# Moving the first level of the ScalarE bank sum from a GpSimd add to an accumulating DMA, with a re-staggered reduction tree, a deeper product ring and relocated start-up staging

A Trainium2 kernel in raw Bass, reviewed for correctness before it was run.

## The reference

~~~python
import numpy as np
import jax
import jax.numpy as jnp
def _softmax(x, axis=-1):
    return jax.nn.softmax(x, axis=axis)
def _gelu(x):
    return jax.nn.gelu(x, approximate=True)
def _silu(x):
    return jax.nn.silu(x)
def _sigmoid(x):
    return jax.nn.sigmoid(x)
def _layernorm(x, axis=-1, eps=1e-05):
    m = jnp.mean(x, axis=axis, keepdims=True)
    v = jnp.var(x, axis=axis, keepdims=True)
    return (x - m) / jnp.sqrt(v + eps)
def _scatter_add(tgt, idx, src, axis=0):
    return tgt.at[idx].add(src)
def _segment_sum(src, seg, n):
    return jax.ops.segment_sum(src, seg, n)
kernel_name = 'mk_dlrm_tower_d1_rec_r8_c0af91'
def setup_inputs(seed: int=0):
    np.random.seed(seed)
    _w = jnp.asarray
    def _rec_inputs():
        import jax
        import jax.numpy as jnp
        _tk = jax.random.key(seed)
        dense_ctx = jax.random.normal(jax.random.fold_in(_tk, 190), (1024, 16), jnp.float32)
        ids = jnp.stack([jax.random.randint(jax.random.fold_in(_tk, 200 + f), (1024,), 0, v, jnp.int32) for f, v in enumerate([1000, 12500, 1250, 12500, 12500, 125000, 1250, 1000, 1000, 1250, 12500, 1000, 125000, 1000, 12500, 1000, 12500, 12500, 12500, 1000, 125000, 1250, 12500, 12500, 125000, 1250, 12500, 12500, 125000, 125000, 12500, 1000, 1250, 1250, 12500, 12500, 12500, 1250, 12500])], axis=1)
        tbl_0 = 0.05 * jax.random.normal(jax.random.fold_in(_tk, 500 + 0), (1000, 16), jnp.float32)
        tbl_1 = 0.05 * jax.random.normal(jax.random.fold_in(_tk, 500 + 1), (12500, 16), jnp.float32)
        tbl_2 = 0.05 * jax.random.normal(jax.random.fold_in(_tk, 500 + 2), (1250, 16), jnp.float32)
        tbl_3 = 0.05 * jax.random.normal(jax.random.fold_in(_tk, 500 + 3), (12500, 16), jnp.float32)
        tbl_4 = 0.05 * jax.random.normal(jax.random.fold_in(_tk, 500 + 4), (12500, 16), jnp.float32)
        tbl_5 = 0.05 * jax.random.normal(jax.random.fold_in(_tk, 500 + 5), (125000, 16), jnp.float32)
        tbl_6 = 0.05 * jax.random.normal(jax.random.fold_in(_tk, 500 + 6), (1250, 16), jnp.float32)
        tbl_7 = 0.05 * jax.random.normal(jax.random.fold_in(_tk, 500 + 7), (1000, 16), jnp.float32)
        tbl_8 = 0.05 * jax.random.normal(jax.random.fold_in(_tk, 500 + 8), (1000, 16), jnp.float32)
        tbl_9 = 0.05 * jax.random.normal(jax.random.fold_in(_tk, 500 + 9), (1250, 16), jnp.float32)
        tbl_10 = 0.05 * jax.random.normal(jax.random.fold_in(_tk, 500 + 10), (12500, 16), jnp.float32)
        tbl_11 = 0.05 * jax.random.normal(jax.random.fold_in(_tk, 500 + 11), (1000, 16), jnp.float32)
        tbl_12 = 0.05 * jax.random.normal(jax.random.fold_in(_tk, 500 + 12), (125000, 16), jnp.float32)
        tbl_13 = 0.05 * jax.random.normal(jax.random.fold_in(_tk, 500 + 13), (1000, 16), jnp.float32)
        tbl_14 = 0.05 * jax.random.normal(jax.random.fold_in(_tk, 500 + 14), (12500, 16), jnp.float32)
        tbl_15 = 0.05 * jax.random.normal(jax.random.fold_in(_tk, 500 + 15), (1000, 16), jnp.float32)
        tbl_16 = 0.05 * jax.random.normal(jax.random.fold_in(_tk, 500 + 16), (12500, 16), jnp.float32)
        tbl_17 = 0.05 * jax.random.normal(jax.random.fold_in(_tk, 500 + 17), (12500, 16), jnp.float32)
        tbl_18 = 0.05 * jax.random.normal(jax.random.fold_in(_tk, 500 + 18), (12500, 16), jnp.float32)
        tbl_19 = 0.05 * jax.random.normal(jax.random.fold_in(_tk, 500 + 19), (1000, 16), jnp.float32)
        tbl_20 = 0.05 * jax.random.normal(jax.random.fold_in(_tk, 500 + 20), (125000, 16), jnp.float32)
        tbl_21 = 0.05 * jax.random.normal(jax.random.fold_in(_tk, 500 + 21), (1250, 16), jnp.float32)
        tbl_22 = 0.05 * jax.random.normal(jax.random.fold_in(_tk, 500 + 22), (12500, 16), jnp.float32)
        tbl_23 = 0.05 * jax.random.normal(jax.random.fold_in(_tk, 500 + 23), (12500, 16), jnp.float32)
        tbl_24 = 0.05 * jax.random.normal(jax.random.fold_in(_tk, 500 + 24), (125000, 16), jnp.float32)
        tbl_25 = 0.05 * jax.random.normal(jax.random.fold_in(_tk, 500 + 25), (1250, 16), jnp.float32)
        tbl_26 = 0.05 * jax.random.normal(jax.random.fold_in(_tk, 500 + 26), (12500, 16), jnp.float32)
        tbl_27 = 0.05 * jax.random.normal(jax.random.fold_in(_tk, 500 + 27), (12500, 16), jnp.float32)
        tbl_28 = 0.05 * jax.random.normal(jax.random.fold_in(_tk, 500 + 28), (125000, 16), jnp.float32)
        tbl_29 = 0.05 * jax.random.normal(jax.random.fold_in(_tk, 500 + 29), (125000, 16), jnp.float32)
        tbl_30 = 0.05 * jax.random.normal(jax.random.fold_in(_tk, 500 + 30), (12500, 16), jnp.float32)
        tbl_31 = 0.05 * jax.random.normal(jax.random.fold_in(_tk, 500 + 31), (1000, 16), jnp.float32)
        tbl_32 = 0.05 * jax.random.normal(jax.random.fold_in(_tk, 500 + 32), (1250, 16), jnp.float32)
        tbl_33 = 0.05 * jax.random.normal(jax.random.fold_in(_tk, 500 + 33), (1250, 16), jnp.float32)
        tbl_34 = 0.05 * jax.random.normal(jax.random.fold_in(_tk, 500 + 34), (12500, 16), jnp.float32)
        tbl_35 = 0.05 * jax.random.normal(jax.random.fold_in(_tk, 500 + 35), (12500, 16), jnp.float32)
        tbl_36 = 0.05 * jax.random.normal(jax.random.fold_in(_tk, 500 + 36), (12500, 16), jnp.float32)
        tbl_37 = 0.05 * jax.random.normal(jax.random.fold_in(_tk, 500 + 37), (1250, 16), jnp.float32)
        tbl_38 = 0.05 * jax.random.normal(jax.random.fold_in(_tk, 500 + 38), (12500, 16), jnp.float32)
        _rk = jax.random.fold_in(_tk, 7)
        W_top1 = 0.0606339 * jax.random.normal(jax.random.fold_in(_tk, 801), (272, 512), jnp.float32)
        W_top2 = 0.0441942 * jax.random.normal(jax.random.fold_in(_tk, 802), (512, 256), jnp.float32)
        W_top3 = 0.0625 * jax.random.normal(jax.random.fold_in(_tk, 803), (256, 1), jnp.float32)
        b_top1 = jnp.zeros((512,), jnp.float32)
        b_top2 = jnp.zeros((256,), jnp.float32)
        return (dense_ctx, ids, tbl_0, tbl_1, tbl_2, tbl_3, tbl_4, tbl_5, tbl_6, tbl_7, tbl_8, tbl_9, tbl_10, tbl_11, tbl_12, tbl_13, tbl_14, tbl_15, tbl_16, tbl_17, tbl_18, tbl_19, tbl_20, tbl_21, tbl_22, tbl_23, tbl_24, tbl_25, tbl_26, tbl_27, tbl_28, tbl_29, tbl_30, tbl_31, tbl_32, tbl_33, tbl_34, tbl_35, tbl_36, tbl_37, tbl_38, W_top1, b_top1, W_top2, b_top2, W_top3)
    dense_ctx, ids, tbl_0, tbl_1, tbl_2, tbl_3, tbl_4, tbl_5, tbl_6, tbl_7, tbl_8, tbl_9, tbl_10, tbl_11, tbl_12, tbl_13, tbl_14, tbl_15, tbl_16, tbl_17, tbl_18, tbl_19, tbl_20, tbl_21, tbl_22, tbl_23, tbl_24, tbl_25, tbl_26, tbl_27, tbl_28, tbl_29, tbl_30, tbl_31, tbl_32, tbl_33, tbl_34, tbl_35, tbl_36, tbl_37, tbl_38, W_top1, b_top1, W_top2, b_top2, W_top3 = _rec_inputs()
    def _L0_rec_setup():
        import jax, jax.numpy as jnp
        import numpy as np
        B, M, D = (1024, 39, 16)
        S1, S2 = (128, 128)
        def _cin_layer(x0, xk, W, b):
            out = jnp.einsum('bhd,bmd,shm->bsd', xk, x0, W) + b[None, :, None]
            return jax.nn.relu(out)
        key = jax.random.key(seed)
        k0, k1, k2 = jax.random.split(key, 3)
        x0 = jax.random.normal(k0, (B, M, D), dtype=jnp.float32)
        W1 = jax.random.normal(k1, (S1, M, M), dtype=jnp.float32) * 0.05
        b1 = jnp.zeros((S1,), dtype=jnp.float32)
        W2 = jax.random.normal(k2, (S2, S1, M), dtype=jnp.float32) * 0.05
        b2 = jnp.zeros((S2,), dtype=jnp.float32)
        return {'x0': x0, 'W1': W1, 'b1': b1, 'W2': W2, 'b2': b2}
    _L0_rec_all = _L0_rec_setup()
    _L0_rec_in = {k: v for k, v in _L0_rec_all.items() if k in ('W1', 'b1', 'W2', 'b2')}
    del _L0_rec_all
    return {'dense_ctx': dense_ctx, 'ids': ids, 'tbl_0': tbl_0, 'tbl_1': tbl_1, 'tbl_2': tbl_2, 'tbl_3': tbl_3, 'tbl_4': tbl_4, 'tbl_5': tbl_5, 'tbl_6': tbl_6, 'tbl_7': tbl_7, 'tbl_8': tbl_8, 'tbl_9': tbl_9, 'tbl_10': tbl_10, 'tbl_11': tbl_11, 'tbl_12': tbl_12, 'tbl_13': tbl_13, 'tbl_14': tbl_14, 'tbl_15': tbl_15, 'tbl_16': tbl_16, 'tbl_17': tbl_17, 'tbl_18': tbl_18, 'tbl_19': tbl_19, 'tbl_20': tbl_20, 'tbl_21': tbl_21, 'tbl_22': tbl_22, 'tbl_23': tbl_23, 'tbl_24': tbl_24, 'tbl_25': tbl_25, 'tbl_26': tbl_26, 'tbl_27': tbl_27, 'tbl_28': tbl_28, 'tbl_29': tbl_29, 'tbl_30': tbl_30, 'tbl_31': tbl_31, 'tbl_32': tbl_32, 'tbl_33': tbl_33, 'tbl_34': tbl_34, 'tbl_35': tbl_35, 'tbl_36': tbl_36, 'tbl_37': tbl_37, 'tbl_38': tbl_38, 'W_top1': W_top1, 'b_top1': b_top1, 'W_top2': W_top2, 'b_top2': b_top2, 'W_top3': W_top3, 'L0_rec_W1': _L0_rec_in['W1'], 'L0_rec_b1': _L0_rec_in['b1'], 'L0_rec_W2': _L0_rec_in['W2'], 'L0_rec_b2': _L0_rec_in['b2']}
def reference(dense_ctx, ids, tbl_0, tbl_1, tbl_2, tbl_3, tbl_4, tbl_5, tbl_6, tbl_7, tbl_8, tbl_9, tbl_10, tbl_11, tbl_12, tbl_13, tbl_14, tbl_15, tbl_16, tbl_17, tbl_18, tbl_19, tbl_20, tbl_21, tbl_22, tbl_23, tbl_24, tbl_25, tbl_26, tbl_27, tbl_28, tbl_29, tbl_30, tbl_31, tbl_32, tbl_33, tbl_34, tbl_35, tbl_36, tbl_37, tbl_38, W_top1, b_top1, W_top2, b_top2, W_top3, L0_rec_W1, L0_rec_b1, L0_rec_W2, L0_rec_b2):
    import jax
    import jax.numpy as jnp
    def _L0_rec_ref(x0, W1, b1, W2, b2):
        import jax, jax.numpy as jnp
        import numpy as np
        B, M, D = (1024, 39, 16)
        S1, S2 = (128, 128)
        def _cin_layer(x0, xk, W, b):
            out = jnp.einsum('bhd,bmd,shm->bsd', xk, x0, W) + b[None, :, None]
            return jax.nn.relu(out)
        x1 = _cin_layer(x0, x0, W1, b1)
        x2 = _cin_layer(x0, x1, W2, b2)
        p1 = x1.sum(axis=-1)
        p2 = x2.sum(axis=-1)
        return jnp.concatenate([p1, p2], axis=-1)
    e = jnp.stack([tbl_0[ids[:, 0]], tbl_1[ids[:, 1]], tbl_2[ids[:, 2]], tbl_3[ids[:, 3]], tbl_4[ids[:, 4]], tbl_5[ids[:, 5]], tbl_6[ids[:, 6]], tbl_7[ids[:, 7]], tbl_8[ids[:, 8]], tbl_9[ids[:, 9]], tbl_10[ids[:, 10]], tbl_11[ids[:, 11]], tbl_12[ids[:, 12]], tbl_13[ids[:, 13]], tbl_14[ids[:, 14]], tbl_15[ids[:, 15]], tbl_16[ids[:, 16]], tbl_17[ids[:, 17]], tbl_18[ids[:, 18]], tbl_19[ids[:, 19]], tbl_20[ids[:, 20]], tbl_21[ids[:, 21]], tbl_22[ids[:, 22]], tbl_23[ids[:, 23]], tbl_24[ids[:, 24]], tbl_25[ids[:, 25]], tbl_26[ids[:, 26]], tbl_27[ids[:, 27]], tbl_28[ids[:, 28]], tbl_29[ids[:, 29]], tbl_30[ids[:, 30]], tbl_31[ids[:, 31]], tbl_32[ids[:, 32]], tbl_33[ids[:, 33]], tbl_34[ids[:, 34]], tbl_35[ids[:, 35]], tbl_36[ids[:, 36]], tbl_37[ids[:, 37]], tbl_38[ids[:, 38]]], axis=1)
    z = _L0_rec_ref(e, L0_rec_W1, L0_rec_b1, L0_rec_W2, L0_rec_b2)
    z = z.reshape(z.shape[0], -1)
    h = jnp.concatenate([z, dense_ctx], axis=1)
    h = jnp.maximum(h @ W_top1 + b_top1, 0.0)
    h = jnp.maximum(h @ W_top2 + b_top2, 0.0)
    y = h @ W_top3
    return y
_drawn_inputs = setup_inputs
def setup_inputs(seed=0):
    import zlib
    import numpy as np
    out = dict(_drawn_inputs(seed))
    spreads = {'b_top1': (0.0, 0.1),
     'b_top2': (0.0, 0.1),
     'L0_rec_b1': (0.0, 0.1),
     'L0_rec_b2': (0.0, 0.1)}
    factors = {'tbl_0': 4.674,
     'tbl_1': 4.495,
     'tbl_2': 6.971,
     'tbl_3': 6.178,
     'tbl_4': 6.773,
     'tbl_5': 7.276,
     'tbl_6': 5.991,
     'tbl_7': 4.59,
     'tbl_8': 8.0,
     'tbl_9': 7.782,
     'tbl_10': 6.045,
     'tbl_11': 5.594,
     'tbl_12': 5.576,
     'tbl_14': 7.806,
     'tbl_15': 6.325,
     'tbl_16': 7.431,
     'tbl_17': 4.893,
     'tbl_18': 5.405,
     'tbl_19': 4.499,
     'tbl_20': 8.0,
     'tbl_21': 3.288,
     'tbl_22': 8.0,
     'tbl_23': 7.22,
     'tbl_24': 7.754,
     'tbl_25': 5.057,
     'tbl_26': 4.465,
     'tbl_27': 6.443,
     'tbl_28': 8.0,
     'tbl_29': 5.207,
     'tbl_30': 4.851,
     'tbl_31': 3.054,
     'tbl_32': 8.0,
     'tbl_33': 7.722,
     'tbl_34': 7.758,
     'tbl_35': 7.267,
     'tbl_36': 8.0,
     'tbl_37': 8.0,
     'tbl_38': 6.5,
     'tbl_13': 4.079}
    for name, (base, spread) in spreads.items():
        noise = np.random.default_rng([zlib.crc32(name.encode()), seed]).standard_normal(out[name].shape)
        drawn = base * np.exp(spread * noise) if base else spread * noise
        out[name] = jnp.asarray(drawn.astype(out[name].dtype))
    for name, factor in factors.items():
        out[name] = (out[name] * factor).astype(out[name].dtype)
    return out
~~~

## The kernel before

This version passed the check below.

~~~python
from contextlib import ExitStack
import numpy as np
import concourse.bass as bass
from concourse import mybir
F32 = mybir.dt.float32
F32R = mybir.dt.float32r
BF16 = mybir.dt.bfloat16
I32 = mybir.dt.int32
ALU = mybir.AluOpType
ACT = mybir.ActivationFunctionType
AX = mybir.AxisListType
P = 128
B, M, D = 1024, 39, 16
S = 128
NCTX, N1, N2 = 16, 512, 256
DC = 4
CH = DC * P
TILES = B // P
CPT = D // DC
CHUNKS = TILES * CPT
CTS = CHUNKS * DC
PARTS = 3
KP = 3
NF = 7
NK = M // 2 + 1
NSPREAD = 1 + NF
F_ROWS = [M * min(KP, NK - KP * t) for t in range(NF)]
MB = 4
NB = -(-M // MB)
BANK_M = [range(MB * k, min(MB * k + MB, M)) for k in range(NB)]
A_BANKS = (1, 3, 5, 7)
V_BANKS = tuple(k for k in range(NB) if k not in A_BANKS)
NA, NV = len(A_BANKS), len(V_BANKS)
V_BEFORE = [sum(len(BANK_M[k]) for k in V_BANKS[:i]) for i in range(NV + 1)]
VM = V_BEFORE[NV]
GB = DC * NB
SPREAD_AT = (3, 5, 8, 11, 14, 17, 20, 23)
CONTRACT_AT = (11, 14, 17, 20, 23, 26, 28)
ECOPY_AT = 0
ACOPY_AT = 4
MAKE_AT = tuple(g + 1 for g in SPREAD_AT[1:])
X1_AT = 29
X1L_AT = 33
P1_AT = 36
PARTS_AT = (25, 27, 31, 38)
MERGE_AT = 21
FOLD_AT = 24
MLP_AT = (6, 12, 20, 28)
F_RING = 3
P_RING = 3
E_SLOTS = 3
def spread_matrices():
    sel = np.zeros((PARTS * M, NSPREAD, P), np.float32)
    for part in range(PARTS):
        for k in range(KP):
            for h in range(M):
                sel[part * M + h, 0, k * M + h] = 1.0
                for t in range(NF):
                    if KP * t + k < NK:
                        sel[part * M + (h + KP * t + k) % M, 1 + t, k * M + h] = 1.0
    return sel
def pair_weights(w1):
    w1 = np.asarray(w1)
    ahead = np.zeros((P, NF, S), w1.dtype)
    back = np.zeros((P, NF, S), w1.dtype)
    for t in range(NF):
        for k in range(KP * t, min(KP * t + KP, NK)):
            for h in range(M):
                p = (k - KP * t) * M + h
                ahead[p, t] = w1[:, h, (h + k) % M]
                if k:
                    back[p, t] = w1[:, (h + k) % M, h]
    return ahead, back
def build(nc, dram, tables, out):
    with ExitStack() as ctx:
        def sb(name, shape, dt=F32):
            return ctx.enter_context(nc.sbuf_tensor(name, shape, dt))
        def ps(name, shape, dt=F32):
            return ctx.enter_context(nc.psum_tensor(name, shape, dt))
        def sem(name):
            return ctx.enter_context(nc.semaphore(name))
        w2h = sb("w2h", [P, M * S], F32R)
        w2l = sb("w2l", [P, M * S], F32R)
        w1 = sb("w1", [P, NF, S])
        spread = sb("spread", [P, NSPREAD, P], BF16)
        wt1 = sb("wt1", [P, 3, N1])
        wt2 = sb("wt2", [P, N1 // P, N2])
        wt3 = sb("wt3", [P, N2 // P])
        bias1 = sb("bias1", [P, 1])
        b2_row = sb("b2_row", [P, S])
        biast1 = sb("biast1", [P, N1 // P])
        biast2 = sb("biast2", [P, N2 // P])
        ident = sb("ident", [P, P], BF16)
        ident_f = sb("ident_f", [P, P])
        ctx_t = sb("ctx_t", [P, B])
        idx = sb("idx", [P, TILES, M], I32)
        emb = sb("emb", [P, E_SLOTS, M * D])
        rest = sb("rest", [P, M * D])
        embp = sb("embp", [P, PARTS, M * D], BF16)
        e_t = sb("e_t", [P, 2, CH], BF16)
        a_sb = sb("a_sb", [P, 2, CH])
        zf = sb("zf", [P, F_RING, CH])
        x1h = sb("x1h", [P, 2, CH], F32R)
        x1l = sb("x1l", [P, 2, CH], F32R)
        p1acc = sb("p1acc", [P, CH])
        prod = sb("prod", [P, P_RING, NA, CH])
        tree = sb("tree", [P, 2, 2 * CH])
        a_sum = sb("a_sum", [P, 2, DC, S])
        acc = sb("acc", [P, 2, 2, DC, S])
        t_sum = sb("t_sum", [P, DC, S])
        p2acc = sb("p2acc", [P, DC, S])
        p1 = sb("p1", [P, P])
        p2 = sb("p2", [P, S])
        p2t = sb("p2t", [P, P])
        h1 = sb("h1", [P, N1 // P, P])
        h2 = sb("h2", [P, N2 // P, P])
        y = sb("y", [P, TILES])
        w2_f = prod[:, :, :, :].rearrange("p r a n -> p (r a n)")[:, 0:M * S]
        spread_f = tree[:, :, :].rearrange("p r n -> p (r n)")[0:PARTS * M, 0:NSPREAD * P]
        w1_back = tree[:, :, :].rearrange("p r n -> p (r n)")[:, 2 * CH:2 * CH + NF * S]
        bank_f = ps("bank_f", [P, 2, CH])
        l1_acc = ps("l1_acc", [P, CH])
        misc = ps("misc", [P, CH])
        bank_a = ps("bank_a", [P, 2, CH])
        bank_v = ps("bank_v", [P, 2, CH])
        misc_t = misc[:, :].bitcast(BF16)
        w2_stage = [(bank_a, 0), (bank_a, 1), (bank_v, 0), (bank_v, 1)]
        back_stage = bank_f[:, :, :].rearrange("p r n -> p (r n)")[:, 0:NF * S]
        in_idx0, in_idx, in_spread, in_ident = sem("in_idx0"), sem("in_idx"), sem("in_spread"), sem("in_ident")
        in_w1, in_w2, in_small = sem("in_w1"), sem("in_w2"), sem("in_small")
        in_emb = [sem(f"in_emb{s}") for s in range(E_SLOTS)]
        out_done = sem("out_done")
        const_cast, back_staged, w1_summed = sem("const_cast"), sem("back_staged"), sem("w1_summed")
        w2h_cast, w2_staged, w2l_made = sem("w2h_cast"), sem("w2_staged"), sem("w2l_made")
        parts_step = sem("parts_step")
        transposed, et_ready = sem("transposed"), sem("et_ready")
        f_spread, a_copied, f_made, f_used = sem("f_spread"), sem("a_copied"), sem("f_made"), sem("f_used")
        x1_relu, x1h_done, x1l_done, l1_free = sem("x1_relu"), sem("x1h_done"), sem("x1l_done"), sem("l1_free")
        p1_done = sem("p1_done")
        bank_ready, a_free, v_step = sem("bank_ready"), sem("a_free"), sem("v_step")
        sum4, sum2, sum1, sum0 = sem("sum4"), sem("sum2"), sem("sum1"), sem("sum0")
        merge_step, p2_done = sem("merge_step"), sem("p2_done")
        mlp_mm, mlp_act = sem("mlp_mm"), sem("mlp_act")
        def wait(eng, s, value):
            if value > 0:
                eng.wait_ge(s, value)
        W2_PIECES = [(CH * k, min(CH * k + CH, M * S)) for k in range(NB)]
        def gathers_before(ct):
            return min((TILES - 1) * M, -(-M * (ct + 7) // 16))
        def v_steps(ct, i):
            return ct * VM + V_BEFORE[i]
        block = ctx.enter_context(nc.Block())
        @block.sync
        def _(sp):
            sp.dma_start(idx[:, 0, :], dram["ids"][0:P, :]).then_inc(in_idx0, 16)
            sp.dma_start(spread_f, dram["spread"]).then_inc(in_spread, 16)
            sp.dma_start(ident_f[:, :], dram["ident"]).then_inc(in_ident, 16)
            sp.dma_start(w1_back, dram["w1_back"].rearrange("p t s -> p (t s)")).then_inc(in_w1, 16)
            sp.dma_start(w1[:, :, :], dram["w1_ahead"]).then_inc(in_w1, 16)
            sp.dma_start(idx[:, 1:, :], dram["ids"][P:, :].rearrange("(t p) f -> p t f", p=P)).then_inc(in_idx, 16)
            for g in range(3):
                a, b = 13 * g * S, 13 * (g + 1) * S
                sp.dma_start(w2_f[:, a:b], dram["w2"][:, a:b]).then_inc(in_w2, 16)
            sp.dma_start(bias1[:, :], dram["b1"]).then_inc(in_small, 16)
            sp.dma_start(b2_row[:, :], dram["b2"]).then_inc(in_small, 16)
            sp.dma_start(wt1[:, 0:2, :], dram["W_top1"][0:2 * S, :].rearrange("(k p) n -> p k n", p=P)
                         ).then_inc(in_small, 16)
            sp.dma_start(wt1[0:NCTX, 2, :], dram["W_top1"][2 * S:, :]).then_inc(in_small, 16)
            sp.dma_start(ctx_t[0:NCTX, :], dram["ctx_t"]).then_inc(in_small, 16)
            sp.dma_start(wt2[:, :, :], dram["W_top2"].rearrange("(k p) n -> p k n", p=P)).then_inc(in_small, 16)
            sp.dma_start(wt3[:, :], dram["W_top3"]).then_inc(in_small, 16)
            sp.dma_start(biast1[:, :], dram["b_top1"]).then_inc(in_small, 16)
            sp.dma_start(biast2[:, :], dram["b_top2"]).then_inc(in_small, 16)
            for tile in range(TILES):
                sp.wait_ge(mlp_act, 4 * (tile + 1))
                sp.dma_start(out[tile * P:(tile + 1) * P, :], y[:, tile:tile + 1]).then_inc(out_done, 16)
            sp.wait_ge(out_done, 16 * TILES)
        @block.gpsimd
        def _(pool):
            def gather(n):
                tile, f = divmod(n, M)
                if f == 0 and tile == 0:
                    pool.wait_ge(in_idx0, 16)
                if f == 0 and tile == 1:
                    pool.wait_ge(in_idx, 16)
                if f == 0 and tile >= E_SLOTS:
                    last = (tile - E_SLOTS + 1) * CPT * DC
                    pool.wait_ge(v_step, v_steps(last, 0))
                    pool.wait_ge(a_free, last * NA)
                    pool.wait_ge(parts_step, 4 * (tile - E_SLOTS + 1))
                nc.gpsimd.indirect_dma_start(
                    out=emb[:, tile % E_SLOTS, f * D:(f + 1) * D], out_offset=None, in_=tables[f],
                    in_offset=bass.IndirectOffsetOnAxis(ap=idx[:, tile, f:f + 1], axis=0),
                ).then_inc(in_emb[tile % E_SLOTS], 16)
            def add_banks(ct):
                pool.wait_ge(a_free, (ct + 1) * NA)
                wait(pool, sum0, ct - 1)
                if ct == 0:
                    pool.wait_ge(const_cast, 2)
                    pool.wait_ge(back_staged, 1)
                src = prod[:, ct % P_RING, :, :].rearrange("p a n -> p (a n)")
                nc.gpsimd.tensor_tensor(tree[:, ct % 2, :], src[:, 0:2 * CH], src[:, 2 * CH:4 * CH], ALU.add
                                        ).then_inc(sum4, 1)
            def add_halves(ct):
                pool.wait_ge(sum4, ct + 1)
                t = tree[:, ct % 2, :]
                nc.gpsimd.tensor_tensor(t[:, 0:CH], t[:, 0:CH], t[:, CH:2 * CH], ALU.add).then_inc(sum2, 1)
            def add_pairs(ct):
                pool.wait_ge(sum2, ct + 1)
                t = tree[:, ct % 2, :]
                nc.gpsimd.tensor_tensor(t[:, 0:2 * S], t[:, 0:2 * S], t[:, 2 * S:4 * S], ALU.add).then_inc(sum1, 1)
            def add_last(ct):
                pool.wait_ge(sum1, ct + 1)
                c, j = divmod(ct, DC)
                if j == 0:
                    wait(pool, merge_step, 3 * (c - 1))
                t = tree[:, ct % 2, :]
                nc.gpsimd.tensor_tensor(a_sum[:, c % 2, j, :], t[:, 0:S], t[:, S:2 * S], ALU.add).then_inc(sum0, 1)
            for n in range(M):
                gather(n)
            begun = M
            for ct in range(CTS):
                for n in range(begun, M + gathers_before(ct)):
                    gather(n)
                begun = max(begun, M + gathers_before(ct))
                add_banks(ct)
                if ct:
                    add_pairs(ct - 1)
                add_halves(ct)
                if ct:
                    add_last(ct - 1)
            add_pairs(CTS - 1)
            add_last(CTS - 1)
        @block.scalar
        def _(act):
            act.wait_ge(in_ident, 16)
            nc.scalar.copy(ident[:, :], ident_f[:, :]).then_inc(const_cast, 1)
            act.wait_ge(in_spread, 16)
            nc.scalar.copy(spread[0:PARTS * M, :, :].rearrange("p u n -> p (u n)"), spread_f).then_inc(const_cast, 1)
            act.wait_ge(in_w1, 32)
            nc.scalar.copy(back_stage, w1_back).then_inc(back_staged, 1)
            for k, (a, b) in enumerate(W2_PIECES):
                act.wait_ge(in_w2, 16 * 3)
                nc.scalar.copy(w2h[:, a:b], w2_f[:, a:b]).then_inc(w2h_cast, 1)
                wait(act, w2l_made, k - 3)
                bank, r = w2_stage[k % 4]
                nc.scalar.copy(bank[:, r, 0:b - a], w2_f[:, a:b]).then_inc(w2_staged, 1)
            act.wait_ge(in_small, 16 * 9)
            def copy_transposed(f):
                act.wait_ge(transposed, f + 1)
                wait(act, f_spread, NSPREAD * (f - 1))
                nc.scalar.copy(e_t[0:PARTS * M, f % 2, :], misc_t[0:PARTS * M, 0:CH]).then_inc(et_ready, 1)
            def copy_a(f):
                act.wait_ge(f_spread, NSPREAD * f + 1)
                wait(act, f_made, NF * (f - 1))
                nc.scalar.copy(a_sb[:, f % 2, :], bank_f[:, 0, :]).then_inc(a_copied, 1)
            def end_layer1(f):
                act.wait_ge(f_used, NF * (f + 1))
                nc.scalar.activation(l1_acc[:, :], l1_acc[:, :], ACT.Relu, bias=bias1[:, 0:1]).then_inc(x1_relu, 1)
                act.wait_ge(x1_relu, f + 1)
                wait(act, bank_ready, (f - 1) * GB)
                nc.scalar.copy(x1h[:, f % 2, :], l1_acc[:, :]).then_inc(x1h_done, 1)
            def scale_bank(ct, i):
                k, tile, d = A_BANKS[i], ct // (CPT * DC), ct % D
                act.wait_ge(bank_ready, ct * NB + k + 1)
                if i == 0:
                    wait(act, sum4, ct - P_RING + 1)
                    act.wait_ge(in_emb[tile % E_SLOTS], 16 * M * (tile // E_SLOTS + 1))
                for n, m in enumerate(BANK_M[k]):
                    last = nc.scalar.activation(prod[:, ct % P_RING, i, n * S:(n + 1) * S],
                                                bank_a[:, i % 2, n * S:(n + 1) * S], ACT.Copy,
                                                scale=emb[:, tile % E_SLOTS, m * D + d:m * D + d + 1])
                last.then_inc(a_free, 1)
            def mlp(tile, layer):
                act.wait_ge(mlp_mm, 4 * tile + layer + 1)
                if layer == 0:
                    nc.scalar.copy(p2t[:, :], misc[:, 0:P]).then_inc(mlp_act, 1)
                    return
                if layer == 3:
                    nc.scalar.copy(y[:, tile:tile + 1], misc[:, 0:1]).then_inc(mlp_act, 1)
                    return
                dst, bias, n = ((h1, biast1, N1), (h2, biast2, N2))[layer - 1]
                for k in range(n // P):
                    last = nc.scalar.activation(dst[:, k, :], misc[:, k * P:(k + 1) * P], ACT.Relu,
                                                bias=bias[:, k:k + 1])
                last.then_inc(mlp_act, 1)
            for c in range(-1, CHUNKS):
                f = c + 1
                for g in range(GB):
                    if f < CHUNKS and g == ECOPY_AT:
                        copy_transposed(f)
                    if f < CHUNKS and g == ACOPY_AT:
                        copy_a(f)
                    if f < CHUNKS and g == X1_AT:
                        end_layer1(f)
                    if c >= CPT and c % CPT == 1 and g in MLP_AT:
                        mlp(c // CPT - 1, MLP_AT.index(g))
                    if c >= 0 and g % NB in A_BANKS:
                        scale_bank(c * DC + g // NB, A_BANKS.index(g % NB))
            for layer in range(4):
                mlp(TILES - 1, layer)
        @block.vector
        def _(dve):
            dve.wait_ge(back_staged, 1)
            nc.vector.tensor_tensor(w1[:, :, :].rearrange("p t s -> p (t s)"),
                                    w1[:, :, :].rearrange("p t s -> p (t s)"), back_stage, ALU.add
                                    ).then_inc(w1_summed, 1)
            for k, (a, b) in enumerate(W2_PIECES):
                dve.wait_ge(w2_staged, k + 1)
                bank, r = w2_stage[k % 4]
                nc.vector.tensor_tensor(w2l[:, a:b], bank[:, r, 0:b - a], w2h[:, a:b].bitcast(F32), ALU.subtract
                                        ).then_inc(w2l_made, 1)
            def make_parts(tile, n):
                slot = tile % E_SLOTS
                if n == 0:
                    dve.wait_ge(in_emb[slot], 16 * M * (tile // E_SLOTS + 1))
                    wait(dve, transposed, tile * CPT)
                    nc.vector.tensor_copy(embp[:, 0, :], emb[:, slot, :]).then_inc(parts_step, 1)
                    return
                dve.wait_ge(parts_step, 4 * tile + n)
                if n == 1:
                    nc.vector.tensor_tensor(rest[:, :], emb[:, slot, :], embp[:, 0, :], ALU.subtract
                                            ).then_inc(parts_step, 1)
                if n == 2:
                    nc.vector.tensor_copy(embp[:, 1, :], rest[:, :]).then_inc(parts_step, 1)
                if n == 3:
                    nc.vector.tensor_tensor(embp[:, 2, :], rest[:, :], embp[:, 1, :], ALU.subtract
                                            ).then_inc(parts_step, 1)
            def make_f(f, t):
                dve.wait_ge(f_spread, NSPREAD * f + t + 2)
                if t == 0:
                    dve.wait_ge(a_copied, f + 1)
                n = NF * f + t
                wait(dve, f_used, n - F_RING + 1)
                nc.vector.tensor_tensor(zf[:, n % F_RING, :], a_sb[:, f % 2, :], bank_f[:, (t + 1) % 2, :], ALU.mult
                                        ).then_inc(f_made, 1)
            def make_x1l(f):
                dve.wait_ge(x1h_done, f + 1)
                nc.vector.tensor_tensor(x1l[:, f % 2, :], l1_acc[:, :], x1h[:, f % 2, :].bitcast(F32), ALU.subtract
                                        ).then_inc(x1l_done, 1)
            def sum_p1(f):
                tile, q = divmod(f, CPT)
                if q == 0:
                    wait(dve, p1_done, tile)
                    nc.vector.tensor_copy(p1acc[:, :], l1_acc[:, :]).then_inc(l1_free, 1)
                    return
                dve.wait_ge(l1_free, f)
                nc.vector.tensor_tensor(p1acc[:, :], p1acc[:, :], l1_acc[:, :], ALU.add).then_inc(l1_free, 1)
                if q == CPT - 1:
                    dve.wait_ge(l1_free, f + 1)
                    wait(dve, mlp_mm, 4 * (tile - 1) + 2)
                    nc.vector.tensor_reduce(p1[:, :], p1acc[:, :].rearrange("p (d b) -> p b d", d=DC), AX.X, ALU.add
                                            ).then_inc(p1_done, 1)
            def scale_add_bank(ct, i):
                k, tile, d = V_BANKS[i], ct // (CPT * DC), ct % D
                c, j = divmod(ct, DC)
                dve.wait_ge(bank_ready, ct * NB + k + 1)
                if i == 0:
                    wait(dve, merge_step, 3 * (c - 1))
                    dve.wait_ge(in_emb[tile % E_SLOTS], 16 * M * (tile // E_SLOTS + 1))
                for n, m in enumerate(BANK_M[k]):
                    step = V_BEFORE[i] + n
                    src = bank_v[:, i % 2, n * S:(n + 1) * S]
                    scale = emb[:, tile % E_SLOTS, m * D + d:m * D + d + 1]
                    dst = acc[:, c % 2, step % 2, j, :]
                    if step >= 2:
                        dve.wait_ge(v_step, ct * VM + step - 1)
                    if step == 1:
                        nc.vector.tensor_scalar(dst, src, scale, None, ALU.mult).then_inc(v_step, 1)
                    else:
                        nc.vector.scalar_tensor_tensor(dst, src, scale, dst if step else b2_row[:, :],
                                                       ALU.mult, ALU.add).then_inc(v_step, 1)
            def merge(c):
                tile, q = divmod(c, CPT)
                dve.wait_ge(v_step, v_steps(4 * c + 4, 0))
                wait(dve, merge_step, 3 * c)
                nc.vector.tensor_tensor(t_sum[:, :, :], acc[:, c % 2, 0, :, :], acc[:, c % 2, 1, :, :], ALU.add
                                        ).then_inc(merge_step, 1)
                dve.wait_ge(sum0, 4 * (c + 1))
                dve.wait_ge(merge_step, 3 * c + 1)
                nc.vector.tensor_tensor(t_sum[:, :, :], t_sum[:, :, :], a_sum[:, c % 2, :, :], ALU.add
                                        ).then_inc(merge_step, 1)
                dve.wait_ge(merge_step, 3 * c + 2)
                if q == 0:
                    wait(dve, p2_done, tile)
                    nc.vector.tensor_scalar(p2acc[:, :, :], t_sum[:, :, :], 0.0, None, ALU.max
                                            ).then_inc(merge_step, 1)
                else:
                    nc.vector.scalar_tensor_tensor(p2acc[:, :, :], t_sum[:, :, :], 0.0, p2acc[:, :, :],
                                                   ALU.max, ALU.add).then_inc(merge_step, 1)
            def fold_p2(tile):
                dve.wait_ge(merge_step, 3 * CPT * (tile + 1))
                wait(dve, mlp_mm, 4 * (tile - 1) + 1)
                nc.vector.tensor_reduce(p2[:, :], p2acc[:, :, :].rearrange("p c s -> p s c"), AX.X, ALU.add
                                        ).then_inc(p2_done, 1)
            for n in range(4):
                make_parts(0, n)
            dve.wait_ge(in_small, 16 * 9)
            for c in range(-1, CHUNKS):
                f = c + 1
                for g in range(GB):
                    if c >= 0 and g % NB in V_BANKS:
                        scale_add_bank(c * DC + g // NB, V_BANKS.index(g % NB))
                    if f < CHUNKS and g in MAKE_AT:
                        make_f(f, MAKE_AT.index(g))
                    if f < CHUNKS and g == X1L_AT:
                        make_x1l(f)
                    if f < CHUNKS and g == P1_AT:
                        sum_p1(f)
                    if c >= 0 and c % CPT == 2 and c // CPT + 1 < TILES and g in PARTS_AT:
                        make_parts(c // CPT + 1, PARTS_AT.index(g))
                    if c >= 1 and g == MERGE_AT:
                        merge(c - 1)
                    if c >= CPT and c % CPT == 0 and g == FOLD_AT:
                        fold_p2(c // CPT - 1)
            merge(CHUNKS - 1)
            fold_p2(TILES - 1)
        @block.tensor
        def _(pe):
            pe.wait_ge(const_cast, 2)
            emb_by_d = embp[:, :, :].rearrange("p a (f d) -> p d (a f)", d=D)
            def transpose_chunk(f):
                tile, q = divmod(f, CPT)
                pe.wait_ge(parts_step, 4 * (tile + 1))
                wait(pe, et_ready, f)
                wait(pe, mlp_act, 4 * ((f - 3) // CPT))
                for d in range(DC):
                    last = nc.tensor.transpose(misc_t[0:PARTS * M, d * P:(d + 1) * P],
                                               emb_by_d[:, q * DC + d, :], ident[:, :])
                last.then_inc(transposed, 1)
            def spread_rows(f, u):
                if u == 0:
                    pe.wait_ge(et_ready, f + 1)
                    wait(pe, f_made, NF * (f - 1) + 6)
                elif u == 2:
                    pe.wait_ge(a_copied, f + 1)
                else:
                    wait(pe, f_made, NF * f + (u - 2 if u > 2 else 0))
                if f == 0 and u == 0:
                    pe.wait_ge(w1_summed, 1)
                nc.tensor.matmul(bank_f[:, u % 2, :], spread[0:PARTS * M, u, :], e_t[0:PARTS * M, f % 2, :],
                                 start=True, stop=True).then_inc(f_spread, 1)
            def contract(f, t):
                n = NF * f + t
                pe.wait_ge(f_made, n + 1)
                if t == 0:
                    pe.wait_ge(w1_summed, 1)
                    wait(pe, l1_free, f)
                    wait(pe, x1l_done, f)
                nc.tensor.matmul(l1_acc[:, :], w1[0:F_ROWS[t], t, :], zf[0:F_ROWS[t], n % F_RING, :],
                                 start=(t == 0), stop=(t == NF - 1)).then_inc(f_used, 1)
            def layer2_bank(c, j, k):
                ct = c * DC + j
                if j == 0 and k == 0:
                    if c == 0:
                        pe.wait_ge(w2l_made, NB)
                    pe.wait_ge(x1l_done, c + 1)
                if k in A_BANKS:
                    i = A_BANKS.index(k)
                    wait(pe, a_free, ct * NA + i - 1)
                    bank = bank_a[:, i % 2, :]
                else:
                    i = V_BANKS.index(k)
                    wait(pe, v_step, v_steps(ct, i - 1) if i else v_steps(ct - 1, NV - 1))
                    bank = bank_v[:, i % 2, :]
                a, b = W2_PIECES[k]
                xh, xl = x1h[:, c % 2, j * P:(j + 1) * P], x1l[:, c % 2, j * P:(j + 1) * P]
                ops = [(xh, w2h), (xh, w2l), (xl, w2h)] if k % 2 == 0 else [(xl, w2h), (xh, w2h), (xh, w2l)]
                for n, (x, w) in enumerate(ops):
                    last = nc.tensor.matmul(bank[:, 0:b - a], x, w[:, a:b], start=(n == 0), stop=(n == 2))
                last.then_inc(bank_ready, 1)
            def mlp(tile, layer):
                if layer == 0:
                    pe.wait_ge(p2_done, tile + 1)
                    wait(pe, mlp_act, 4 * tile)
                    pe.wait_ge(et_ready, min(CHUNKS, CPT * (tile + 1) + 3))
                    nc.tensor.transpose(misc[:, 0:P], p2[:, :], ident_f[:, :]).then_inc(mlp_mm, 1)
                    return
                pe.wait_ge(mlp_act, 4 * tile + layer)
                if layer == 1:
                    pe.wait_ge(p1_done, tile + 1)
                    pe.wait_ge(in_small, 16 * 9)
                    src = [(p1[:, :], wt1[:, 0, :]), (p2t[:, :], wt1[:, 1, :]),
                           (ctx_t[0:NCTX, tile * P:(tile + 1) * P], wt1[0:NCTX, 2, :])]
                    n = N1
                elif layer == 2:
                    src = [(h1[:, k, :], wt2[:, k, :]) for k in range(N1 // P)]
                    n = N2
                else:
                    for k in range(N2 // P):
                        last = nc.tensor.matmul(misc[:, 0:1], h2[:, k, :], wt3[:, k:k + 1],
                                                start=(k == 0), stop=(k == N2 // P - 1))
                    last.then_inc(mlp_mm, 1)
                    return
                for o in range(n // P):
                    for k, (x, w) in enumerate(src):
                        last = nc.tensor.matmul(misc[:, o * P:(o + 1) * P], w[:, o * P:(o + 1) * P], x,
                                                start=(k == 0), stop=(k == len(src) - 1))
                last.then_inc(mlp_mm, 1)
            for c in range(-1, CHUNKS):
                f = c + 1
                for g in range(GB):
                    if f < CHUNKS and g == 0:
                        transpose_chunk(f)
                    if f < CHUNKS and g in SPREAD_AT:
                        spread_rows(f, SPREAD_AT.index(g))
                    if f < CHUNKS and g in CONTRACT_AT:
                        contract(f, CONTRACT_AT.index(g))
                    if c >= CPT and c % CPT == 1 and g in MLP_AT:
                        mlp(c // CPT - 1, MLP_AT.index(g))
                    if c >= 0:
                        layer2_bank(c, g // NB, g % NB)
            for layer in range(4):
                mlp(TILES - 1, layer)
def kernel(**inputs):
    from concourse import bacc
    from concourse.bass_utils import run_bass_kernel_spmd
    nc = bacc.Bacc("TRN2", target_bir_lowering=False, num_devices=1)
    arrays = {}
    def load(name, a):
        a = np.ascontiguousarray(a)
        arrays[name] = a
        return nc.dram_tensor(name, a.shape, mybir.dt.from_np(a.dtype), kind="ExternalInput").ap()
    def columns(a):
        return np.asarray(a).reshape(-1, P).T
    ahead, back = pair_weights(inputs["L0_rec_W1"])
    dram = {
        "ids": load("ids", inputs["ids"]),
        "spread": load("spread_const", spread_matrices().reshape(PARTS * M, NSPREAD * P)),
        "ident": load("ident_const", np.eye(P, dtype=np.float32)),
        "w1_ahead": load("w1_ahead", ahead),
        "w1_back": load("w1_back", back),
        "w2": load("w2_by_h", np.asarray(inputs["L0_rec_W2"]).transpose(1, 2, 0).reshape(S, M * S)),
        "ctx_t": load("ctx_transposed", np.asarray(inputs["dense_ctx"]).T),
        "W_top1": load("w_top1", inputs["W_top1"]),
        "W_top2": load("w_top2", inputs["W_top2"]),
        "W_top3": load("w_top3", columns(inputs["W_top3"])),
        "b1": load("cin_b1", columns(inputs["L0_rec_b1"])),
        "b2": load("cin_b2", np.broadcast_to(np.asarray(inputs["L0_rec_b2"]), (P, S))),
        "b_top1": load("mlp_b1", columns(inputs["b_top1"])),
        "b_top2": load("mlp_b2", columns(inputs["b_top2"])),
    }
    tables = [load(f"tbl_{f}", inputs[f"tbl_{f}"]) for f in range(M)]
    out = nc.dram_tensor("y_out", (B, 1), F32, kind="ExternalOutput").ap()
    build(nc, dram, tables, out)
    result = run_bass_kernel_spmd(nc, [arrays], core_ids=[0])
    return result.results[0]["y_out"]
~~~

## The change

GpSimd sums the four scaled banks that ScalarE leaves in `prod`, and its widest add is 1024 columns per step. The change hands that add to an accumulating DMA which folds the upper half of a `prod` slot onto the lower half, so GpSimd starts at the 512-column add. To hide the DMA's latency, the later adds run one step behind, `prod` grows to four slots, and the merge and fold on VectorE move later in the chunk. `tree` shrinks to one bank per slot, so the spread constants are staged in the fourth `prod` slot and `w1_back` starts at the front of `tree`.

~~~diff
--- before.py
+++ after.py
@@ -42,13 +42,13 @@
 X1_AT = 29
 X1L_AT = 33
 P1_AT = 36
 PARTS_AT = (25, 27, 31, 38)
-MERGE_AT = 21
-FOLD_AT = 24
+MERGE_AT = 31
+FOLD_AT = 34
 MLP_AT = (6, 12, 20, 28)
 F_RING = 3
-P_RING = 3
+P_RING = 4
 E_SLOTS = 3
 def spread_matrices():
     sel = np.zeros((PARTS * M, NSPREAD, P), np.float32)
     for part in range(PARTS):
@@ -103,9 +103,9 @@
         x1h = sb("x1h", [P, 2, CH], F32R)
         x1l = sb("x1l", [P, 2, CH], F32R)
         p1acc = sb("p1acc", [P, CH])
         prod = sb("prod", [P, P_RING, NA, CH])
-        tree = sb("tree", [P, 2, 2 * CH])
+        tree = sb("tree", [P, 2, CH])
         a_sum = sb("a_sum", [P, 2, DC, S])
         acc = sb("acc", [P, 2, 2, DC, S])
         t_sum = sb("t_sum", [P, DC, S])
         p2acc = sb("p2acc", [P, DC, S])
@@ -115,10 +115,10 @@
         h1 = sb("h1", [P, N1 // P, P])
         h2 = sb("h2", [P, N2 // P, P])
         y = sb("y", [P, TILES])
         w2_f = prod[:, :, :, :].rearrange("p r a n -> p (r a n)")[:, 0:M * S]
-        spread_f = tree[:, :, :].rearrange("p r n -> p (r n)")[0:PARTS * M, 0:NSPREAD * P]
-        w1_back = tree[:, :, :].rearrange("p r n -> p (r n)")[:, 2 * CH:2 * CH + NF * S]
+        spread_f = prod[:, 3, :, :].rearrange("p a n -> p (a n)")[0:PARTS * M, 0:NSPREAD * P]
+        w1_back = tree[:, :, :].rearrange("p r n -> p (r n)")[:, 0:NF * S]
         bank_f = ps("bank_f", [P, 2, CH])
         l1_acc = ps("l1_acc", [P, CH])
         misc = ps("misc", [P, CH])
         bank_a = ps("bank_a", [P, 2, CH])
@@ -137,9 +137,10 @@
         f_spread, a_copied, f_made, f_used = sem("f_spread"), sem("a_copied"), sem("f_made"), sem("f_used")
         x1_relu, x1h_done, x1l_done, l1_free = sem("x1_relu"), sem("x1h_done"), sem("x1l_done"), sem("l1_free")
         p1_done = sem("p1_done")
         bank_ready, a_free, v_step = sem("bank_ready"), sem("a_free"), sem("v_step")
-        sum4, sum2, sum1, sum0 = sem("sum4"), sem("sum2"), sem("sum1"), sem("sum0")
+        sum2, sum1, sum0 = sem("sum2"), sem("sum1"), sem("sum0")
+        in_sum = [sem(f"in_sum{r}") for r in range(2)]
         merge_step, p2_done = sem("merge_step"), sem("p2_done")
         mlp_mm, mlp_act = sem("mlp_mm"), sem("mlp_act")
         def wait(eng, s, value):
             if value > 0:
@@ -193,19 +194,17 @@
                     in_offset=bass.IndirectOffsetOnAxis(ap=idx[:, tile, f:f + 1], axis=0),
                 ).then_inc(in_emb[tile % E_SLOTS], 16)
             def add_banks(ct):
                 pool.wait_ge(a_free, (ct + 1) * NA)
+                src = prod[:, ct % P_RING, :, :].rearrange("p a n -> p (a n)")
+                nc.gpsimd.dma_start(src[:, 0:2 * CH], src[:, 2 * CH:4 * CH], accum_op=ALU.add).then_inc(in_sum[ct % 2], 16)
+            def add_halves(ct):
+                pool.wait_ge(in_sum[ct % 2], 16 * (ct // 2 + 1))
                 wait(pool, sum0, ct - 1)
                 if ct == 0:
-                    pool.wait_ge(const_cast, 2)
                     pool.wait_ge(back_staged, 1)
                 src = prod[:, ct % P_RING, :, :].rearrange("p a n -> p (a n)")
-                nc.gpsimd.tensor_tensor(tree[:, ct % 2, :], src[:, 0:2 * CH], src[:, 2 * CH:4 * CH], ALU.add
-                                        ).then_inc(sum4, 1)
-            def add_halves(ct):
-                pool.wait_ge(sum4, ct + 1)
-                t = tree[:, ct % 2, :]
-                nc.gpsimd.tensor_tensor(t[:, 0:CH], t[:, 0:CH], t[:, CH:2 * CH], ALU.add).then_inc(sum2, 1)
+                nc.gpsimd.tensor_tensor(tree[:, ct % 2, :], src[:, 0:CH], src[:, CH:2 * CH], ALU.add).then_inc(sum2, 1)
             def add_pairs(ct):
                 pool.wait_ge(sum2, ct + 1)
                 t = tree[:, ct % 2, :]
                 nc.gpsimd.tensor_tensor(t[:, 0:2 * S], t[:, 0:2 * S], t[:, 2 * S:4 * S], ALU.add).then_inc(sum1, 1)
@@ -224,12 +223,15 @@
                     gather(n)
                 begun = max(begun, M + gathers_before(ct))
                 add_banks(ct)
                 if ct:
+                    add_halves(ct - 1)
+                if ct > 1:
+                    add_last(ct - 2)
+                if ct:
                     add_pairs(ct - 1)
-                add_halves(ct)
-                if ct:
-                    add_last(ct - 1)
+            add_last(CTS - 2)
+            add_halves(CTS - 1)
             add_pairs(CTS - 1)
             add_last(CTS - 1)
         @block.scalar
         def _(act):
@@ -263,9 +265,9 @@
             def scale_bank(ct, i):
                 k, tile, d = A_BANKS[i], ct // (CPT * DC), ct % D
                 act.wait_ge(bank_ready, ct * NB + k + 1)
                 if i == 0:
-                    wait(act, sum4, ct - P_RING + 1)
+                    wait(act, sum2, ct - P_RING + 1)
                     act.wait_ge(in_emb[tile % E_SLOTS], 16 * M * (tile // E_SLOTS + 1))
                 for n, m in enumerate(BANK_M[k]):
                     last = nc.scalar.activation(prod[:, ct % P_RING, i, n * S:(n + 1) * S],
                                                 bank_a[:, i % 2, n * S:(n + 1) * S], ACT.Copy,
~~~

## The check

The check is the build for the chip, then a run in the instruction-level simulator with its race detector on. The run must end, and the outputs must be finite and agree with the reference within bounds. The ways it can end:

A. it passes
B. a data race: two accesses to the same memory (SBUF, PSUM or DRAM) that nothing orders, a PSUM bank conflict among them
C. a semaphore race: a wait that different increments can meet, or an increment or clear that is not ordered with a wait and can change what the wait sees
D. deadlock or hang: instructions wait on each other for ever, whether the build finds the cycle, the simulator stops, or the run times out
E. NaN or inf turns up in an output or on the way
F. wrong values: finite, but they differ from the reference by more than the check allows
G. a read of memory that was never written or still holds another tile's data, or an access out of bounds
H. the build refuses the kernel: no space, an operand or instruction that the hardware rules do not allow, or a check of the builder such as low-precision accumulation
I. the chip stops the program with an error

## The review, before the run

**Accumulating DMA on `prod`.**
- `add_banks(ct)` waits `a_free >= (ct+1)*NA`. All 16 activations of the slot are then finished, so both the source and the accumulated destination have been written.
- The two operands are columns 0:1024 and 1024:2048 of one slot, so they do not overlap.
- The transfer is fp32 and issued from GpSimd, the queue that the Trainium skill's "DMA: Bandwidth & Descriptors" page requires for accumulation. Its rows are 4096 contiguous bytes on 128 partitions.
- While the DMA for ct runs, ScalarE can write only the slots of ct+1 to ct+3.

**Slot reuse.** ScalarE's first write for ct waits `wait(act, sum2, ct - P_RING + 1)`, which is `sum2 >= ct-3`. That means `add_halves(ct-4)` has finished. It had itself waited for that slot's DMA, so the DMA's accesses and GpSimd's reads all precede the overwrite. For ct 0 to 3 no wait is needed.

**`in_sum` counts.**
- DMA ct adds 16 to `in_sum[ct % 2]`, and `add_halves(ct)` waits `16 * (ct // 2 + 1)`.
- Trip ct+1 waits for DMA ct, and trip ct+2 issues the next DMA on that semaphore. Only one DMA per semaphore is ever in flight, so no other DMA's partial increments can meet the wait.
- The final count is 64 × 16 = 1024.

**Tree order on GpSimd.**
- Trip ct runs banks(ct), halves(ct-1), last(ct-2), pairs(ct-1).
- `add_pairs` waits `sum2`, and `add_last` waits `sum1 >= ct+1`, set by the previous trip's pairs.
- `add_halves(ct)` overwrites `tree[ct%2]` after `sum0 >= ct-1`, which means last(ct-2) is done.
- The tail runs last(126), halves(127), pairs(127), last(127). Every stage therefore runs exactly 128 times.
- The columns fold 2048→1024→512→256→128, with the same pairing as before.

**`a_sum`.** `add_last` at j=0 waits `merge_step >= 3*(c-1)`, so merge(c-2) has read the half being reused. `merge` waits `sum0 >= 4*(c+1)`.

**Deadlock through the later merge.**
- At trip c, merge(c-1) needs `sum0 >= 4c`. That comes from last(4c-1), now in GpSimd trip 4c+1, which needs ScalarE to finish ct=4c+1 at g=17.
- VectorE waits there only at g=31, having served every V bank through g=30, so PE and ScalarE can reach g=17. Leaving the merge at 21 would have left little slack.
- The fold at g=34 needs `merge_step >= 3c`, and merge(c-1) at g=31 supplies it. PE first needs `p2_done` at g=6 of the next trip.
- `acc` reuse in trip c+1 waits `3*c`, and merge(c-1) was issued before it.
- The first gather of tile t is issued at ct=16t-22 and waits only for ct below 16t-32. The last is issued at trip 16t-7, ahead of `make_parts(t)` around ct=16t-6. Neither wait forms a cycle.

**Start-up aliases.**
- `w2_f` covers flat columns 0:4992 of `prod`. Slot 3 starts at 6144, so `spread_f` (1024 wide) does not overlap it.
- ScalarE reads `spread_f`, and its first write to slot 3 is at ct=3. That write is also ordered through `const_cast` → PE → `bank_ready`. Dropping the GpSimd wait on `const_cast` is therefore sound.
- `w1_back` uses 896 of `tree`'s 1024 columns. GpSimd's first tree write still waits `back_staged`.

**Space.** `prod` grows by 8 KiB and `tree` shrinks by 4 KiB. The total is about 153 KiB per partition against about 208 KiB usable. PSUM is unchanged.

**Numerics.** These are the same fp32 additions with the same pairing. Only the unit performing the first one changes.

**Least trusted place.** It is `dma_start(..., accum_op=ALU.add)` with source and destination in one SBUF tensor. The ordering around it is complete. What remains is whether the builder and simulator accept that form and model it as an fp32 read-modify-write. The documented rules allow an SBUF destination.

Chances: A 0.85, B 0.04, C 0.02, D 0.03, E 0.01, F 0.02, G 0.01, H 0.02, I 0.00.

Forecast: A

## The result

The version passed the check. It also gave the right result on a Trainium2 chip.

## An earlier try

An earlier version of this change failed with a semaphore race:

~~~text
SemaphoreRace: Pool (I-273) waits for semaphore $132 in_sum >= 16, which can be met by Pool (I-263) (incremented it to 16) and also by Pool (I-271) (incremented it to 32): on hardware the wait may pass after either.
~~~

From that version to this one:

~~~diff
--- before.py
+++ after.py
@@ -138,7 +138,8 @@
         x1_relu, x1h_done, x1l_done, l1_free = sem("x1_relu"), sem("x1h_done"), sem("x1l_done"), sem("l1_free")
         p1_done = sem("p1_done")
         bank_ready, a_free, v_step = sem("bank_ready"), sem("a_free"), sem("v_step")
-        in_sum, sum2, sum1, sum0 = sem("in_sum"), sem("sum2"), sem("sum1"), sem("sum0")
+        sum2, sum1, sum0 = sem("sum2"), sem("sum1"), sem("sum0")
+        in_sum = [sem(f"in_sum{r}") for r in range(2)]
         merge_step, p2_done = sem("merge_step"), sem("p2_done")
         mlp_mm, mlp_act = sem("mlp_mm"), sem("mlp_act")
         def wait(eng, s, value):
@@ -195,9 +196,9 @@
             def add_banks(ct):
                 pool.wait_ge(a_free, (ct + 1) * NA)
                 src = prod[:, ct % P_RING, :, :].rearrange("p a n -> p (a n)")
-                nc.gpsimd.dma_start(src[:, 0:2 * CH], src[:, 2 * CH:4 * CH], accum_op=ALU.add).then_inc(in_sum, 16)
+                nc.gpsimd.dma_start(src[:, 0:2 * CH], src[:, 2 * CH:4 * CH], accum_op=ALU.add).then_inc(in_sum[ct % 2], 16)
             def add_halves(ct):
-                pool.wait_ge(in_sum, 16 * (ct + 1))
+                pool.wait_ge(in_sum[ct % 2], 16 * (ct // 2 + 1))
                 wait(pool, sum0, ct - 1)
                 if ct == 0:
                     pool.wait_ge(back_staged, 1)
~~~

## Why

**One semaphore per DMA in flight.** The earlier try decides this point.
- It used a single `in_sum` with `pool.wait_ge(in_sum, 16 * (ct + 1))`. The threshold 16 occurs only for ct=0, so the reported wait is `add_halves(0)`.
- In code order, trip 1 issues `add_banks(1)` and then `add_halves(0)`. DMA 0 and DMA 1 can therefore both be outstanding when the wait is reached. The tool names one increment to 16 and one to 32.
- The Trainium skill's "DMA: Bandwidth & Descriptors" page explains why this matters. Each engine of a DMA posts its own share of the 16, so early shares of a later DMA can fill the count of one that has not landed.
- Here DMA ct adds to `in_sum[ct % 2]`. Trip ct+1 uses the other semaphore and then waits for DMA ct. Only trip ct+2 issues the next DMA on the same semaphore, so one DMA per semaphore is in flight.

**The threshold had to change with the split.** The wait is `16 * (ct // 2 + 1)`. Had `16 * (ct + 1)` stayed, `add_halves(1)` in trip 2 would ask `in_sum[1]` for 32. By then only DMA 1 has been issued on it. DMA 3 comes in trip 3, later on the same engine, so GpSimd would wait for ever (not run).

**DMA operands.** `pool.wait_ge(a_free, (ct + 1) * NA)` puts all of ScalarE's writes to the slot before the transfer. The source and the accumulated destination are disjoint column ranges. `add_halves(ct)` reads the slot only after the full increment.

**Reuse of a `prod` slot.** ScalarE waits `wait(act, sum2, ct - P_RING + 1)`, which is `sum2 >= ct-3`. So `add_halves(ct-4)`, the last reader of the slot, is done, and that add had itself waited for the slot's DMA. A threshold one lower would let ScalarE overwrite the slot with nothing ordering it after that read (not run).

**Reuse of `tree` and the stagger.** `wait(pool, sum0, ct - 1)` in `add_halves` means `add_last(ct-2)` has read the slot. That add is issued in trip ct, ahead of `add_halves(ct)` in trip ct+1. Loop and tail together run each stage 128 times.

**The merge and the fold moved together.** In trip c, `merge(c-1)` at g=31 needs `sum0 >= 4c`. GpSimd produces it in trip 4c+1, which needs ScalarE only through g=17. `fold_p2` at g=34 waits for `merge_step` of 3c, which that merge supplies. With `MERGE_AT = 31` and `FOLD_AT` left at 24, the fold in trip c=4 would come first on VectorE and wait for 12. Only 9 would have been posted, and `merge(3)` would sit later on the same engine: a deadlock (not run).

**Staging.** `spread_f` starts at flat column 6144 of `prod`, past the 4992 columns of `w2_f`. ScalarE first writes slot 3 at ct=3. PE's `pe.wait_ge(const_cast, 2)` and ScalarE's wait on `bank_ready` put that write after the copy out of `spread_f`. `w1_back` takes 896 of the 1024 columns of `tree`, and `add_halves(0)` waits for `back_staged`.

**What the evidence does not settle.** The earlier try isolates only the semaphore split. No run shown tests the ring depth, the merge position or the staging alone. No times are shown, so whether the change is faster is open.

## On a chip

For this version a chip run is reported and its result was right, so this SBUF-to-SBUF accumulating DMA gave right sums there in that run, as it did in the simulator. A right result does not show that every completion timing is safe. That rests on the semaphore waits in the code, since the Trainium skill's "DMA: Bandwidth & Descriptors" page says nothing holds the bytes between an accumulating DMA's read and its write.

## The review in hindsight

The forecast was right. The step that decided it is under `in_sum` counts: "Only one DMA per semaphore is ever in flight, so no other DMA's partial increments can meet the wait." This is the property that the earlier try lacked. The review got it from the trip order, with trip ct+1 waiting and trip ct+2 issuing again, and did not merely note that two semaphores exist.

The slot-reuse step was equally sound: it carried `sum2 >= ct-3` back to `add_halves(ct-4)` and to that slot's DMA.

One remark in the deadlock paragraph does not bear on deadlock. "Leaving the merge at 21 would have left little slack" is a remark about speed. By the same count GpSimd needs ScalarE only through g=17, so 21 closes no cycle by that path (not run). The sharper point there was that the fold had to stay after the merge. The review confirmed that `merge(c-1)` at g=31 supplies the fold, but did not say that a fold left at 24 would hang.

The place it trusted least, the builder's and simulator's handling of `accum_op` within one tensor, proved sound.

## What to carry to other kernels

When a compute instruction is replaced by a DMA whose wait is deferred, count how many of those DMAs can be in flight at each wait, and give each one in flight its own semaphore. Recompute every threshold for the split: the count per semaphore grows only with the DMAs issued on that semaphore. The earlier try shows that a cumulative threshold on one semaphore shared by two DMAs in flight is refused as a race when it counts only one of them. The hardware reason is that a DMA's increments arrive piecemeal, from engines that finish independently.
